# A change to a kernel

A Trainium2 kernel in raw Bass. Each change is traced through the code before it is run; then its result is given, and at the end why.

## The inputs

From the reference program:

~~~python
kernel_name = 'mk_gnn_resnorm_d4_gnn_r8_47b7a5'
~~~

The reference program's inputs, by name, type and shape:

~~~text
x: float32 [12500, 64]
src: int32 [412500]
dst: int32 [412500]
edge_attr_32: float32 [412500, 32]
edge_type_64: int32 [412500]
edge_weight1: float32 [412500, 1]
L0_gnn_basis: float32 [64, 64, 64]
L0_gnn_comp: float32 [64, 64]
L0_gnn_bias: float32 [64]
L0_gnn_res_w: float32 [64, 64]
L0_gnn_res_b: float32 [64]
L0_gnn_gamma: float32 [64]
L0_gnn_beta: float32 [64]
L1_gnn_W1: float32 [64, 128]
L1_gnn_b1: float32 [128]
L1_gnn_W2: float32 [128, 64]
L1_gnn_b2: float32 [64]
L2_gnn_mW1: float32 [160, 128]
L2_gnn_mb1: float32 [128]
L2_gnn_mW2: float32 [128, 64]
L2_gnn_mb2: float32 [64]
L2_gnn_uW1: float32 [128, 128]
L2_gnn_ub1: float32 [128]
L2_gnn_uW2: float32 [128, 64]
L2_gnn_ub2: float32 [64]
~~~

## The kernel

This version passes the check below. Parts that the changes do not touch are left out, as marked.

~~~python
import numpy as np
import concourse.bass as bass
from concourse import mybir
from contextlib import ExitStack
F32 = mybir.dt.float32
I32 = mybir.dt.int32
BF16 = mybir.dt.bfloat16
ALU = mybir.AluOpType
ACT = mybir.ActivationFunctionType
AX = mybir.AxisListType
N = 12500
E = 412500
# ... lines 13 to 16 left out
K = 24
KB = 26
EB = K * P
NB = 135
NR = 64
NQ = K // 4
ACCW = NP + P
NPAD = NB * EB - E
KL = -(-E // P) - (NB - 1) * K
FAR = 1 << 20
NCH = NB * K
MW = 4 * K + 1
# ... lines 29 to 33 left out
MA = 5 * KA + 1
# ... lines 35 to 45 left out
def build(nc, x, xT, meta, metaA, dstp, d0, d0s, jrow, half, dstr, wgt, efT, base, basa, ident, iota, basis, compT, l0v, res_wT,
          W1, l1b1, W2, l1b2, mW1, mb1, mW2, mb2, uW1, ub1, uW2, ub2, out):
    ctx = ExitStack()
    with ctx:
# ... lines 50 to 84 left out
        mt = [sb(f"mt{j}", [P, MA], I32) for j in range(2)]
        ix = [sb(f"ix{j}", [P, KA], I32) for j in range(2)]
        rel = [sb(f"rel{j}", [P, K]) for j in range(2)]
        PT_ = ctx.enter_context(nc.psum_tensor("ps", [P, 4096], F32))
# ... lines 89 to 130 left out
        def at(b, n):
            return type(b) is int and b == n
        def reg(e, v):
            return v if type(v) is int else e.snap(v)
# ... lines 135 to 323 left out
        def typed_pass(sm, block, s):
# ... lines 325 to 348 left out
            wgt_ = [mt[j][:, MA - KA:MA].bitcast(F32) for j in range(2)]
            def two(v):
                return v.rearrange("p (s k) -> p s k", k=KA)
            def sync(e):
                def load(b, j):
                    e.dma_start(mt[j][:, :], metaA[b]).then_inc(sm[f"m{j}"], 16)
                def store(b, j, i):
                    if at(b, NA - 1):
                        e.wait_ge(sm[f"av{(TL - 1) % 3}"], copied(b, TL - 1))
                    else:
                        e.wait_ge(sm[f"av{(TR - 1) % 3}"], reg(e, copied(b, TR - 1)))
                    e.dma_start(Aj[j][i], aj[j]).then_inc(sm[f"o{j}"], 16)
                def turn(b, j, i):
                    if type(b) is not int or b + 2 < NA:
                        b = reg(e, b)
                        e.wait_ge(sm["pw"], reg(e, b + 1))
# ... lines 365 to 372 left out
            def gpsimd(e):
                def turn(b, j, i):
                    if not at(b, 0):
                        e.wait_ge(sm["pe"], reg(e, b))
                    e.wait_ge(sm["ix"], reg(e, b + 1))
# ... lines 378 to 383 left out
            def vector(e):
# ... lines 385 to 392 left out
                def prep(b, j, loaded, n):
                    e.wait_ge(sm[f"m{j}"], loaded)
                    nc.vector.scalar_tensor_tensor(out=ix[j][:, :], in0=mt[j][:, 0:KA], scalar=float(NR),
                                                   in1=mt[j][:, KA:2 * KA], op0=ALU.mult, op1=ALU.add).then_inc(sm["ix"], 1)
                    nc.vector.tensor_scalar(cl[j][:, 0:KA], mt[j][:, 0:KA], 7, None, ALU.logical_shift_right)
                    nc.vector.tensor_scalar(cl[j][:, KA:2 * KA], mt[j][:, 0:KA], P - 1, None, ALU.bitwise_and)
                    nc.vector.tensor_tensor(vw[j][:, 0:KA], mt[j][:, 2 * KA:3 * KA], mt[j][:, 3 * KA:4 * KA], ALU.subtract)
                    nc.vector.tensor_tensor(vw[j][:, KA:2 * KA], mt[j][:, 3 * KA + 1:4 * KA + 1], mt[j][:, 2 * KA:3 * KA],
                                            ALU.subtract)
                    nc.vector.tensor_tensor(rl[j][:, :], mt[j][:, 2 * KA:3 * KA], mt[j][:, 3 * KA:3 * KA + 1].to_broadcast([P, KA]),
# ... lines 403 to 421 left out
                def turn(b, j, i):
                    first, last, b = at(b, 0), at(b, NA - 1), reg(e, b)
                    n, c0, c1, c2 = reg(e, b + 1), reg(e, 3 * b), reg(e, 3 * b + 1), reg(e, 3 * b + 2)
# ... lines 425 to 431 left out
                    if not last:
                        prep(b + 1, 1 - j, 16 * (i + 1 + j), reg(e, b + 2))
# ... lines 434 to 454 left out
            def tensor(e):
                e.sem_inc(sm["pe"], 1)
                def turn(b, j, i):
                    first, last, b = at(b, 0), at(b, NA - 1), reg(e, b)
                    n, done = reg(e, b + 1), [reg(e, 3 * b + h) for h in range(4)]
# ... lines 460 to 480 left out
            def scalar(e):
                e.sem_inc(sm["o0"], 16)
                e.sem_inc(sm["o1"], 16)
                def turn(b, j, i):
                    done = [reg(e, 3 * b + h) for h in (1, 2, 3)]
# ... lines 486 to 494 left out
        def conv(table, tag, stores):
            def body(sm, block, s):
# ... lines 497 to 510 left out
                def load(e, h, b, j, i):
                    u = 2 * j + h
                    if type(b) is int:
# ... lines 514 to 530 left out
                def vector(e):
# ... lines 532 to 555 left out
                    def turn(b, j, i):
                        if type(b) is not int or b:
# ... lines 558 to 575 left out
                def tensor(e):
# ... lines 577 to 586 left out
                    def turn(b, j, i):
                        e.wait_ge(sm["ce"], 8 * b + 4)
                        for h in range(2):
                            e.wait_ge(sm[f"w{2 * j + h}"], 16 * i + 16)
                            for c in range(NT // 2):
                                t = NT // 2 * h + c
                                if type(b) is int and t % PT == 0:
# ... lines 594 to 597 left out
                            if h == 0 and (type(b) is not int or b):
# ... lines 599 to 617 left out
        def general(sm, table, typed, wide, stores=0):
# ... lines 619 to 627 left out
            def chunks(e, f):
                with e.Fori(0, NB, 1) as b:
                    with e.Fori(0, K, 1) as k:
                        f(b, k, b * K + k)
# ... lines 632 to 634 left out
            def sync(e):
# ... lines 636 to 642 left out
                def f(b, k, c):
                    e.wait_ge(sm["sk"], c + 1)
                    e.dma_start(mI, meta[b][:, 0:3 * K].rearrange("p (s k) -> p s k", k=K)[:, :, bass.ds(k, 1)],
# ... lines 646 to 649 left out
                e.wait_ge(sm["sk"], NB * K + 1)
# ... lines 651 to 695 left out
            def vector(e):
# ... lines 697 to 739 left out
                def g(t):
                    e.wait_ge(sm["st"], t + (NB * K + 1))
# ... lines 742 to 748 left out
        def ln_vector(e, link, sm, src, d, sq, pre=None):
# ... lines 750 to 1033 left out
                        e.wait_ge(sm["ep"], g - 1)
                        e.wait_ge(sm["eq"], g - 1)
                    for h in range(2):
                        for t in range(n):
                            last = nc.tensor.matmul(PS[2 + 2 * h + g % 2][:, t * P:(t + 1) * P],
                                                    xT2[g % 2][:, t * P:(t + 1) * P],
                                                    wA[:, h * P:(h + 1) * P], start=True, stop=True)
                        last.then_inc(sm["pp"], 1)
            @block.vector
            def _(e):
                link = chain(e, sm["d"])
                for v in (OH[1][:, 3000:3000 + P], wA[64:128, :], wB[64:128, :], wC[64:128, :]):
                    nc.vector.memset(v, 0.0).then_inc(sm["zq"], 1)
                for g, (t0, n) in enumerate(GRP):
                    e.wait_ge(sm["pe"], g + 1)
                    a = PS[g % 2][:, 0:n * P].rearrange("p (t f) -> p t f", f=P)[:, :, 0:64]
                    nc.vector.tensor_tensor(z3[:, t0:t0 + n, :], a, bc_f(dinv[:, t0:t0 + n], n, 64),
                                            ALU.mult).then_inc(sm["ev"], 1)
                e.wait_ge(sm["ev"], NG)
                e.wait_ge(sm["xb"], 1)
                def pre(p):
                    link(nc.vector.tensor_tensor(z3[:, PC[p], :], z3[:, PC[p], :], x3[:, PC[p], :], ALU.add))
                step = ln_vector(e, link, sm, z3, z3, sq3, pre)
                for p in range(NPC + 1):
                    step(p)
                e.wait_ge(sm["r"], 1)
                link(nc.vector.reciprocal(st2[:, :], st2[:, :]))
                for p in range(NPC):
                    nc.vector.tensor_tensor(x3[:, PC[p], :], z3[:, PC[p], :], bc_f(st2[:, PC[p]], PT),
                                            ALU.mult).then_inc(sm["tv"], 1)
                for g, (t0, n) in enumerate(GRP):
                    e.wait_ge(sm["pp"], 2 * g + 2)
                    if g >= 3:
                        e.wait_ge(sm[f"o{g % 3}"], 32 * (g // 3))
                    b = PS[4 + g % 2][:, 0:n * P].rearrange("p (t f) -> p t f", f=P)
                    nc.vector.tensor_tensor(pq[g % 3][:, 0:n, 128:256], b,
                                            bc_t(vec(V_MB1, 128), n, P), ALU.add).then_inc(sm["eq"], 1)
            @block.gpsimd
            def _(e):
                nc.gpsimd.tensor_tensor(x3, x3, bc_t(vec(V_B2), NT, 64), ALU.add).then_inc(sm["xb"], 1)
                e.wait_ge(sm["ev"], NG)
                nc.gpsimd.memset(acc[:, :], 0.0)
            @block.scalar
            def _(e):
                for p in range(NPC):
                    ln_scalar(e, sm, z3, sq3, p)
                roots(e, sm, 1, st2[:, :])
                def xcopy(g):
                    n = GRP[g][1]
                    e.wait_ge(sm["xt"], g + 1)
                    if g >= 2:
                        e.wait_ge(sm["pp"], 2 * g - 2)
                    nc.scalar.activation(xT2[g % 2][0:64, 0:n * P], PS[g % 2][0:64, 0:n * P], ACT.Copy).then_inc(sm["xc"], 1)
                xcopy(0)
                for g, (t0, n) in enumerate(GRP):
                    if g + 1 < NG:
                        xcopy(g + 1)
                    e.wait_ge(sm["pp"], 2 * g + 1)
                    if g >= 3:
                        e.wait_ge(sm[f"o{g % 3}"], 32 * (g // 3))
                    b = PS[2 + g % 2][:, 0:n * P].rearrange("p (t f) -> p t f", f=P)
                    nc.scalar.activation(pq[g % 3][:, 0:n, 0:128], b, ACT.Copy).then_inc(sm["ep"], 1)
        def wide(sm, block, s):
            HR, ST = 96, 3
            C = K // ST
            HK, NH, SW = K // 2, K * P // 2, C * P
            oh = [OH[j][:, 0:K * P // 2].bitcast(BF16).rearrange("p (k n) -> p k n", n=P) for j in range(2)]
            gv = [G[j][:, 0:K * P].rearrange("p (k n) -> p k n", n=P) for j in range(2)]
            parts = [v.bitcast(BF16) for v in (OH[0][:, K * P // 2:K * P // 2 + 3 * SW // 2],
                                               OH[1][:, K * P // 2:K * P // 2 + 3 * SW // 2], Z[:, K * P:K * P + 3 * SW // 2])]
            part = [v.rearrange("p (c s f) -> p s c f", c=C, s=3) for v in parts]
            te = [Z[:, 0:K * P], s.enter_context(nc.sbuf_tensor("te", [P, K * P], F32))[:, :]]
            dr = s.enter_context(nc.sbuf_tensor("dr", [HR, K * P], I32))
            total = s.enter_context(nc.sbuf_tensor("total", [P, P], F32))
            qw = [[s.enter_context(nc.sbuf_tensor(f"qw{j}{h}", [P, P], F32)) for h in range(2)] for j in range(2)]
            step = [PT_[:, SW * q:SW * (q + 1)] for q in range(ST)]
            step3 = [v.rearrange("p (c f) -> p c f", f=P) for v in step]
            ag = PS[6][:, 0:3 * P]
            ioP, col, turned = PS[7][:, 0:P], PS[7][0:HR, P:P + 2], PS[6][:, 3 * P:4 * P]
            def sync(e):
# ... lines 1114 to 1128 stand in the diff
                for j in range(2):
                    e.wait_ge(sm[f"m{j}"], 16 * (NB // 2 + 1 - j))
                    e.wait_ge(sm[f"f{j}"], 48 * (NB // 2 + 1 - j))
                e.wait_ge(sm["dq"], 16 * NB)
            def gpsimd(e):
                def turn(b, j, i):
                    if not at(b, 0):
                        e.wait_ge(sm["x2"], reg(e, b))
                    e.wait_ge(sm[f"m{j}"], 16 * i + 16)
                    e.sem_inc(sm["pool"], 1)
                    for k in range(KL if at(b, NB - 1) else K):
                        e.indirect_dma_start(gv[j][:, k, :], None, Pd,
                                             bass.IndirectOffsetOnAxis(ap=mt[j][:, k:k + 1], axis=0)
                                             ).then_inc(sm[f"g{j}"], 16)
                short_blocks(e, turn, NB)
            def vector(e):
                e.sem_inc(sm["x2"], 1)
# ... lines 1146 to 1151 stand in the diff
                                            mt[j][:, 3 * K:3 * K + 1].to_broadcast([P, K]), ALU.subtract).then_inc(sm["rel"], 1)
                    e.wait_ge(sm["rel"], n)
                    e.wait_ge(sm["dq"], row)
                    nc.vector.tensor_tensor(te[j][0:HR, :].rearrange("p (h n) -> p h n", h=2),
                                            dr[:, :].rearrange("p (h n) -> p h n", h=2),
                                            col.unsqueeze(2).to_broadcast([HR, 2, NH]), ALU.is_equal).then_inc(sm["ot"], 1)
                def targets(j):
                    nc.vector.tensor_tensor(oh[j], bc_t(ioP, K, P), bc_f(rel[j][:, 0:K], K, P),
                                            ALU.is_equal).then_inc(sm["oh"], 1)
                def gather(q, j, n):
                    e.wait_ge(sm[f"p{q}"], n)
                    nc.vector.tensor_tensor(step[q], step[q], G[j][:, SW * q:SW * (q + 1)], ALU.add).then_inc(sm[f"x{q}"], 1)
                def middle(q, n):
                    e.wait_ge(sm[f"hi{q}"], n)
                    nc.vector.scalar_tensor_tensor(out=step3[q], in0=step3[q], scalar=0.0, in1=part[q][:, 0], op0=ALU.max,
                                                   op1=ALU.subtract).then_inc(sm[f"y{q}"], 1)
                def low(q, n):
                    e.wait_ge(sm[f"c{q}"], n)
                    nc.vector.tensor_tensor(part[q][:, 2], step3[q], part[q][:, 1], ALU.subtract).then_inc(sm[f"o{q}"], 1)
                def add_parts(b):
                    e.wait_ge(sm["ag"], b)
                    nc.vector.tensor_reduce(total[:, :], ag.rearrange("p (s f) -> p f s", s=3), AX.X,
                                            ALU.add).then_inc(sm["sm"], 1)
                def add(b, n):
                    at = e.value_load(basei[0:1, bass.ds(b, 1)], min_val=0, max_val=N)
                    e.wait_ge(sm["tr"], n)
                    dst = acc[:, bass.ds(at, P)]
                    nc.vector.tensor_tensor(dst, dst, turned, ALU.add).then_inc(sm["acc"], 1)
                def turn(b, j, i):
                    first, last, b = at(b, 0), at(b, NB - 1), reg(e, b)
                    n = reg(e, b + 1)
                    if not last:
                        prep(1 - j, 16 * (i + 1 + j), reg(e, b + 2), 16 * b + 32)
                    e.wait_ge(sm[f"g{j}"], 16 * K * i + 16 * (KL if last else K))
                    gather(0, j, n)
                    if last:
                        middle(0, n)
                        add_parts(b)
                        add(b - 1, b)
                        low(0, n)
                        return
                    gather(1, j, n)
                    middle(0, n)
                    gather(2, j, n)
                    if not first:
                        add_parts(b)
                    middle(1, n)
                    if not first:
                        add(b - 1, b)
                    low(0, n)
                    middle(2, n)
                    low(1, n)
                    low(2, n)
                    targets(1 - j)
                e.wait_ge(sm["io"], 1)
                prep(0, 16, 1, 16)
                targets(0)
                short_blocks(e, turn, NB)
                add_parts(NB)
                add(NB - 1, NB)
            def scalar(e):
                def load(b, j):
                    for h in range(2):
                        at = e.value_load(halfi[0:1, bass.ds(2 * b + h, 1)], min_val=0, max_val=N)
                        e.dma_start(qw[j][h][0:HR, :], Qd[bass.ds(at, HR), :]).then_inc(sm[f"f{j}"], 16)
                def high(q, n):
                    e.wait_ge(sm[f"x{q}"], n)
                    nc.scalar.activation(part[q][:, 0], step3[q], ACT.Relu).then_inc(sm[f"hi{q}"], 1)
                def middle(q, n):
                    e.wait_ge(sm[f"y{q}"], n)
                    nc.scalar.activation(part[q][:, 1], step3[q], ACT.Copy).then_inc(sm[f"c{q}"], 1)
                def turn(b, j, i):
                    n = reg(e, b + 1)
                    high(0, n)
                    if at(b, NB - 1):
                        middle(0, n)
                        return
                    high(1, n)
                    middle(0, n)
                    high(2, reg(e, b + 2))
                    middle(1, n)
                    middle(2, n)
                    if type(b) is not int or b + 2 < NB:
# ... lines 1235 to 1238 left out
            def tensor(e):
# ... lines 1240 to 1245 left out
                def agg(j, q, chunks=K):
# ... lines 1247 to 1256 left out
                def turn(b, j, i):
                    first, last, b = at(b, 0), at(b, NB - 1), reg(e, b)
                    nxt = 1 if at(b, NB - 2) else 0 if last else ST
                    n = reg(e, b + 1)
                    if not first:
                        turned_sum(b)
                    for q in range(1 if last else ST):
                        e.wait_ge(sm[f"o{q}"], n)
                        agg(j, q, KL if last else K)
# ... lines 1266 to 1271 left out
                e.wait_ge(sm["ot"], 1)
# ... lines 1273 to 1426 left out
        edge_phase(["m0", "m1", "f0", "f1", "dq", "w", "io", "ot", "oh", "rel", "pool", "ag", "tr", "sm", "acc"] + [
# ... lines 1428 to 1430 left out
def _blocks(a, fill, NB=NB, K=K):
    full = np.empty(((NB + 2) * K * P,), a.dtype)
    full[:E], full[E:] = a.reshape(-1), fill
    return full.reshape(NB + 2, K, P).transpose(0, 2, 1)
def kernel(**inputs):
# ... lines 1436 to 1451 left out
    d0 = np.full((max((NB + 2) * K, (NA + 2) * KA) + 1,), N, np.int32)
    d0[:-(-E // P)] = g["dst"][::P]
    d0a = np.stack([d0[KA * b:KA * b + KA + 1] for b in range(NA + 2)])
    d0b = np.stack([d0[K * b:K * b + K + 1] for b in range(NB + 2)])
    arrays = {
        "x": xp.reshape(NT, P, 64).transpose(1, 0, 2).reshape(P, NT * 64),
        "xT": xp.T,
        "meta": np.concatenate([src, typ, dst, np.broadcast_to(d0b[:, None, :], (NB + 2, P, K + 1))], axis=2),
# ... lines 1460 to 1462 left out
        "half": d0[None, :(NB + 2) * K:K // 2],
# ... lines 1464 to 1468 left out
        "efT": ef.reshape(NB + 2, K, P, 32).transpose(0, 3, 1, 2),
# ... lines 1470 to 1501 left out
~~~

## The check

Each version is built for the chip and then run in the instruction-level simulator with its race detector on. The run must end, and the outputs must be finite and agree with the reference within bounds. A version can fail by a data race, a semaphore race, a deadlock, NaN or inf, wrong values, a read of memory that it has not written, or a refusal by the build. The simulator fills memory that was never written with NaN and refuses most reads of bytes that still belong to an earlier tile.

## Change 1, to the kernel above

~~~diff
--- before.py
+++ after.py
@@ -1114,15 +1114,21 @@
                 for j in range(2):
                     for h in range(2):
                         e.dma_start(qw[j][h][HR:P, :], mW1[128:160, :]).then_inc(sm["w"], 16)
+                def indices(b, j):
+                    e.dma_start(mt[j][:, 0:MW], meta[b]).then_inc(sm[f"m{j}"], 16)
                 def load(b, j):
-                    e.dma_start(mt[j][:, 0:MW], meta[b]).then_inc(sm[f"m{j}"], 16)
                     e.dma_start(dr[:, :], dstr[b].to_broadcast([HR, K * P])).then_inc(sm["dq"], 16)
                     e.dma_start(te[j][HR:P, :], efT[b].rearrange("f c n -> f (c n)")).then_inc(sm[f"f{j}"], 16)
                 def turn(b, j, i):
                     if type(b) is not int or b + 2 < NB:
+                        e.wait_ge(sm[f"g{j}"], 16 * K * i + 16 * K)
+                        e.wait_ge(sm["rel"], reg(e, b + 1))
+                        indices(b + 2, j)
                         e.wait_ge(sm["x2"], reg(e, b + 2))
                         load(b + 2, j)
+                indices(0, 0)
                 load(0, 0)
+                indices(1, 1)
                 e.wait_ge(sm["ot"], 1)
                 load(1, 1)
                 short_blocks(e, turn, NB)
@@ -1146,6 +1152,8 @@
                 nc.vector.tensor_copy(ioP, io[:, :]).then_inc(sm["io"], 1)
                 def prep(j, loaded, n, row):
                     e.wait_ge(sm[f"m{j}"], loaded)
+                    if type(n) is not int or n > 1:
+                        e.wait_ge(sm["ot"], n - 1)
                     nc.vector.tensor_scalar(col, mt[j][0:HR, 3 * K:4 * K].rearrange("p (h k) -> p h k", h=2)[:, :, 0],
                                             pcol[0:HR, :], None, ALU.add)
                     nc.vector.tensor_tensor(rel[j][:, 0:K], mt[j][:, 2 * K:3 * K],
~~~

### Trace

1. Hunks in order.
 - Sync: the `meta` load into `mt[j][:, 0:MW]` (`m{j}`) leaves `load` for a new `indices`. `load` keeps `dr` (`dq`) and `te[j][HR:P]` (`f{j}`).
 - Sync `turn`: new waits on `g{j}` and `rel`, then `indices(b + 2, j)`, then the old `x2` wait and `load`.
 - Sync prologue: `indices(1, 1)` moves ahead of the `ot` wait.
 - Vector `prep`: for n > 1 a wait `ot >= n - 1` is added before `col` (PS[7]) is written.

2. Who reads `mt[j]` in `wide`? Gpsimd's 24 indirect DMAs read columns 0:24; vector's `prep` reads 48:72 and 72:96 in two instructions, the second incrementing `rel`. Overwriting for block b+2 needs both finished for block b. For b=0: `g0 >= 384`, where 24 DMAs give 24*16 = 384, so all index reads are over. `rel >= 1` comes from `prep(0, 16, 1, 16)`. For b=1, i=0: `g1 >= 384`, `rel >= 2`, from the prep in vector turn 0. For b=132, i=66: `g0 >= 25728`, which is 67 full blocks; the short block 134 (KL = 3223 - 3216 = 7) is not waited on here.

3. Does `rel` cover the preceding `col` instruction, which also reads `mt`? The Trainium skill (PSUM) calls the VectorE queue strict FIFO, and `col` stands before the `rel` instruction. The same FIFO order is what makes `wait_ge(sm["rel"], n)` stand for the finished `col` write before the compare. Covered.

4. Can the new waits be met by later increments? Block b+2's `g{j}` increments follow gpsimd's `m{j} >= 16*(i+1)+16`, which needs `indices(b+2)`, issued after sync's wait. Block b's waits on `m{j}` are passed too: gpsimd's precedes the gathers counted by `g{j}`, vector's precedes `rel` = b+1. So one load per `m{j}` is in flight. `rel` is incremented by one engine in order.

5. The earlier `mt` arrival drops an ordering that prep had through `m` (load after `x2`). What depended on it?
 - `col` is a single buffer read by the previous compare. The new `ot >= n - 1` closes this: in turn 0, n=2 waits for 1, given by prep(0); in turn 133, n=135 waits for 134.
 - `rel[j]` for block b+1 was last read by `targets` for block b-1, at the end of turn b-2. The compare in turn b-1's prep comes after that in the FIFO, and `ot >= b+1` waits for exactly that compare.
 - `te[j][0:HR]` is written after `wait_ge(sm["dq"], row)`; that `dr` load still follows `x2 >= b+1`, as before.

6. Is `dr` still safe? `load(b+2)` waits `x2 >= b+2`: one initial increment plus gathers for blocks 0..b. Vector turn b runs prep(b+1), the last reader of `dr`, before `gather(2, j, n)`. Closed.

7. Could gpsimd overwrite `G[j]` early, now that indices arrive sooner? It waits `x2 >= b` before block b, meaning `gather(2)` of block b-2 is done and the two earlier gathers with it. At b=1 only the initial count 1 is needed, and `gv[1]` has no earlier gather in this pass.

8. Deadlock? Sync turn b needs block b's gathers (`x2 >= b`, `m{j}` from turn b-2) and prep(b) (vector turn b-1, fed by `m` and `dq` from sync turn b-2). It then needs gather 2 of block b, behind prep(b+1), whose `m` and `dq` come from sync turn b-1. Nothing points forward. The `ot` wait sits behind its own incrementing instruction on vector.

9. Prologue: `indices(1, 1)` writes `mt[1]` before `ot`. The printed first readers are gpsimd block 1 (`m1 >= 16`) and prep for block 1 (`loaded` = 16*(0+1+0) = 16). `mt[0]` was already loaded at this point. Phase boundaries are left out.

10. Final counts: `m0` 16*68, `m1` 16*67, one `indices` per block: 68 even, 67 odd. They agree. Expressions such as `n - 1` and `16 * K * i + 16 * K` have printed counterparts (`b - 1`, vector's `g{j}` wait). No `pool` waiters are printed.

11. No fault found. The riskiest new access is the early write of `mt[j]` for block b+2, closed by `e.wait_ge(sm[f"g{j}"], 16 * K * i + 16 * K)` with the `rel` wait; next is `col`, closed by the `ot` wait. The forecast is a pass.

Verdict before the run: it passes the check (chance of passing: 86 in 100).

### Result

The version passed the check. It also gave the right result on a Trainium2 chip.

## Why change 1 passed

A near version failed with a data race:

~~~text
RaceCondition: Single-core race (core 0)
WRITE(ps) without proper synchronization with prior op READ(ps) which is DVE instruction #6026, but this WRITE is only synchronized with DVE instructions through #6025.
Prior Instruction I-13543 : DVE TensorTensor wait:S[dq]>=16 out=[dt.float32@Z_set:[[6370, 96], [1, 3072]]] in=[dt.int32@dr_set:[[3072, 96], [1, 3072]], dt.float32@ps_set+3712:[[4096, 96], [1, 2], [0, 1536]]] op=AluOpType.is_equal  update:S[ot]++1
[cut]
~~~

From that version to this one:

~~~diff
--- before.py
+++ after.py
@@ -1153,4 +1153,6 @@
                 def prep(j, loaded, n, row):
                     e.wait_ge(sm[f"m{j}"], loaded)
+                    if type(n) is not int or n > 1:
+                        e.wait_ge(sm["ot"], n - 1)
                     nc.vector.tensor_scalar(col, mt[j][0:HR, 3 * K:4 * K].rearrange("p (h k) -> p h k", h=2)[:, :, 0],
                                             pcol[0:HR, :], None, ALU.add)
~~~

The single `col` buffer in PS[7] is where this could most easily break. `prep` rewrites it for block b+1, and for block 1, without the new wait, nothing makes that write wait for the previous block's `is_equal` compare. From block 2 on, the `hi0` wait in the vector turn before also orders it, since `hi0` follows `gather(0, ...)`, which is queued behind that compare.

Before the change, the `m{j}` wait carried that order. The `meta` load for block b+1 followed `x2 >= b+1`, and the `x2` step came from `gather(2, ...)`, queued behind prep(b)'s compare. For block 1, the load followed `wait_ge(sm["ot"], 1)`. `indices` now issues ahead of the `x2` and `ot` waits, so `m{j}` no longer says anything about the compare.

`e.wait_ge(sm["ot"], n - 1)` restores the order: in turn 0, n = 2 waits for prep(0)'s compare.

The near version lacks only those two lines. Its message names prep(0)'s compare, #6026, with `wait:S[dq]>=16`, reading `ps_set+3712`; 3712 = 7*512 + 128, which is `col`. The write is synchronized only through #6025, likely the `rel` subtract. The writing instruction is not named; it is likely the `col` write of prep for block 1.

The deciding rule is read from the message together with the two added lines: for the race detector, a DVE write must be synchronized with an earlier DVE read of the same bytes, and program order does not count. The early overwrite of `mt[j]` is closed by the `g{j}` and `rel` waits. A variant without those is not shown here.

The trace in hindsight. The forecast was right. Step 5 decided it: it saw that the earlier `mt` arrival removes the order `m` carried and closed `col` with `ot >= n - 1`. The near version's race confirms that this was the exposed place.

Step 3 took queue order as completion order from a page that says only that the VectorE queue is strict FIFO. The message's "through #6025" and the pass agree with counting completions that way in the simulator. Step 9 left the phase boundaries open; the pass settles them for the simulator, and the chip run gave the right result. The final ranking put the `mt[j]` overwrite above `col`; the run shows only `col` failing when unguarded.

To carry over. When a load is moved earlier, list every buffer whose reuse was ordered only through that load's semaphore, including a single scratch buffer written and read on one engine. Check that a new wait on the last reader replaces the lost order.
